# Prologue reordered: last look-ahead tile after KT and QT, first left-half normalisation split into two tile pairs, bias scaling issued earlier

A Trainium2 kernel in raw Bass, reviewed for correctness before it was run.

## The reference

~~~python
import numpy as np
import jax
import jax.numpy as jnp
def _softmax(x, axis=-1):
    return jax.nn.softmax(x, axis=axis)
def _gelu(x):
    return jax.nn.gelu(x, approximate=True)
def _silu(x):
    return jax.nn.silu(x)
def _sigmoid(x):
    return jax.nn.sigmoid(x)
def _layernorm(x, axis=-1, eps=1e-05):
    m = jnp.mean(x, axis=axis, keepdims=True)
    v = jnp.var(x, axis=axis, keepdims=True)
    return (x - m) / jnp.sqrt(v + eps)
def _scatter_add(tgt, idx, src, axis=0):
    return tgt.at[idx].add(src)
def _segment_sum(src, seg, n):
    return jax.ops.segment_sum(src, seg, n)
kernel_name = 'mk_macaron_d1_jaxref_r4_767e16'
def setup_inputs(seed: int=0):
    np.random.seed(seed)
    _w = jnp.asarray
    def _L0_attn_setup():
        import jax, jax.numpy as jnp
        import numpy as np
        EMBED = 256
        HEADS = 16
        key = jax.random.key(seed)
        ks = jax.random.split(key, 6)
        N, S = (1, 1024)
        half = EMBED // 2
        x = jax.random.normal(ks[0], (N, S, EMBED), dtype=jnp.float32)
        Wq = jax.random.normal(ks[1], (half, half), dtype=jnp.float32) * 0.02
        Wk = jax.random.normal(ks[2], (half, half), dtype=jnp.float32) * 0.02
        Wv = jax.random.normal(ks[3], (half, half), dtype=jnp.float32) * 0.02
        Wo = jax.random.normal(ks[4], (EMBED, half), dtype=jnp.float32) * 0.02
        bo = jnp.zeros((EMBED,), dtype=jnp.float32)
        return {'x': x, 'Wq': Wq, 'Wk': Wk, 'Wv': Wv, 'Wo': Wo, 'bo': bo}
    _L0_attn_in = _L0_attn_setup()
    def _L0_ffn_setup():
        import jax, jax.numpy as jnp
        import numpy as np
        B, N, D = (4, 512, 256)
        SPARSITY = 0.01
        key = jax.random.key(seed)
        k1, k2, k3 = jax.random.split(key, 3)
        x = jax.random.normal(k1, (B, N, D), dtype=jnp.float32)
        spatial = jax.random.normal(k2, (D, D), dtype=jnp.float32) * 0.02
        freq = jnp.fft.fft(spatial, axis=-1)
        k = int(D * SPARSITY)
        mag = jnp.abs(freq)
        kth = jax.lax.top_k(mag, k)[0][:, -1:]
        w_sparse = jnp.where(mag >= kth, freq, 0.0 + 0j)
        bias = jax.random.normal(k3, (D,), dtype=jnp.float32) * 0.01
        return {'x': x, 'w_freq_real': jnp.real(w_sparse).astype(jnp.float32), 'w_freq_imag': jnp.imag(w_sparse).astype(jnp.float32), 'bias': bias}
    _L0_ffn_in = _L0_ffn_setup()
    _d = {'L0_attn_x': _L0_attn_in['x'], 'L0_attn_Wq': _L0_attn_in['Wq'], 'L0_attn_Wk': _L0_attn_in['Wk'], 'L0_attn_Wv': _L0_attn_in['Wv'], 'L0_attn_Wo': _L0_attn_in['Wo'], 'L0_attn_bo': _L0_attn_in['bo'], 'L0_ffn_w_freq_real': _L0_ffn_in['w_freq_real'], 'L0_ffn_w_freq_imag': _L0_ffn_in['w_freq_imag'], 'L0_ffn_bias': _L0_ffn_in['bias']}
    _x0 = _d['L0_attn_x']
    _d['L0_attn_x'] = jax.random.normal(jax.random.fold_in(jax.random.key(seed), 1), (8, 512, 256), dtype=_x0.dtype)
    del _x0
    return _d
def reference(L0_attn_x, L0_attn_Wq, L0_attn_Wk, L0_attn_Wv, L0_attn_Wo, L0_attn_bo, L0_ffn_w_freq_real, L0_ffn_w_freq_imag, L0_ffn_bias):
    def _L0_attn_ref(x, Wq, Wk, Wv, Wo, bo):
        import jax, jax.numpy as jnp
        import numpy as np
        EMBED = 256
        HEADS = 16
        N, S, E = x.shape
        H = HEADS
        Dh = E // 2 // H
        scale = float(E // H) ** 0.5
        left = x[..., :E // 2]
        q = (left @ Wq.T).reshape(N, S, H, Dh)
        k = (left @ Wk.T).reshape(N, S, H, Dh)
        v = (left @ Wv.T).reshape(N, S, H, Dh)
        energy = jnp.einsum('nqhd,nkhd->nqkh', q, k)
        att = jax.nn.softmax(energy / scale, axis=2)
        out = jnp.einsum('nqkh,nkhd->nqhd', att, v)
        out = out.reshape(N, S, E // 2)
        return out @ Wo.T + bo
    def _L0_ffn_ref(x, w_freq_real, w_freq_imag, bias):
        import jax, jax.numpy as jnp
        import numpy as np
        B, N, D = (4, 512, 256)
        SPARSITY = 0.01
        w = jax.lax.complex(w_freq_real, w_freq_imag)
        x_freq = jnp.fft.fft(x, axis=-1)
        y_freq = jnp.einsum('bnd,do->bno', x_freq, w)
        y = jnp.real(jnp.fft.ifft(y_freq, axis=-1))
        return y + bias
    x = L0_attn_x
    x = x + 0.5 * _L0_ffn_ref(_layernorm(x, axis=-1), L0_ffn_w_freq_real, L0_ffn_w_freq_imag, L0_ffn_bias)
    x = x + _L0_attn_ref(_layernorm(x, axis=-1), L0_attn_Wq, L0_attn_Wk, L0_attn_Wv, L0_attn_Wo, L0_attn_bo)
    x = x + 0.5 * _L0_ffn_ref(_layernorm(x, axis=-1), L0_ffn_w_freq_real, L0_ffn_w_freq_imag, L0_ffn_bias)
    return x
_drawn_inputs = setup_inputs
def setup_inputs(seed=0):
    import zlib
    import numpy as np
    out = dict(_drawn_inputs(seed))
    spreads = {'L0_attn_bo': (0.0, 0.1)}
    factors = {'L0_attn_Wq': 8.0,
     'L0_attn_Wk': 8.0,
     'L0_attn_Wv': 8.0,
     'L0_attn_Wo': 8.0,
     'L0_ffn_bias': 6.884}
    for name, (base, spread) in spreads.items():
        noise = np.random.default_rng([zlib.crc32(name.encode()), seed]).standard_normal(out[name].shape)
        drawn = base * np.exp(spread * noise) if base else spread * noise
        out[name] = jnp.asarray(drawn.astype(out[name].dtype))
    for name, factor in factors.items():
        out[name] = (out[name] * factor).astype(out[name].dtype)
    return out
~~~

## The kernel before

This version passed the check below.

Parts that the change does not touch are left out, as marked.

~~~python
import concourse.bass as bass
from concourse import mybir
from contextlib import ExitStack
import math
F32 = mybir.dt.float32
F32R = mybir.dt.float32r
BF16 = mybir.dt.bfloat16
I32 = mybir.dt.int32
ALU = mybir.AluOpType
ACT = mybir.ActivationFunctionType
AX = mybir.AxisListType
B, S, E = 8, 512, 256
H, Dh = 16, 8
HD = H * Dh
P = 128
T = S // P
C = E // P
PARTS = 2
TERMS = PARTS * PARTS
ROWS = TERMS * Dh
LANES = P // ROWS
SLOTS = H // LANES
ROW_SIGNALS = 16 * 2 * PARTS
EPS = 1e-5
SCORE_SCALE = 1.0 / float(E // H) ** 0.5
SAFE_SCORE = 60.0
SAFE_PRODUCT = (SAFE_SCORE / SCORE_SCALE) ** 2 / 1.05
NORM_POWER = -0.5
QUADS = 16
PAIRS = 2 * QUADS
PRING = 4
SRING = 3
HALF = E // 2 + 1
COL = 32
DEN = 2 * Dh
LEFT, RIGHT = 0, 1
STEADY = {0: [("F2_3", -2, LEFT), ("F1_0a", 2, RIGHT)], 1: [("F1_0", 2, RIGHT)],
          2: [("WO_0", -1, LEFT), ("WO_1", -1, RIGHT)], 3: [("WO_2", -1, LEFT), ("WO_3", -1, RIGHT)],
          4: [("KT_0", 1, RIGHT), ("F1_1a", 2, LEFT)], 5: [("F1_1", 2, LEFT), ("V_0", 1, RIGHT)],
          6: [("KT_1", 1, RIGHT), ("F1_2a", 2, LEFT)], 7: [("F1_2", 2, LEFT), ("V_1", 1, RIGHT)], 8: [("QT_0", 1, RIGHT)],
          9: [("QT_1", 1, RIGHT), ("F1_3a", 2, LEFT)], 10: [("F1_3", 2, LEFT)],
          11: [("N", 1, RIGHT), ("F2_0a", -1, LEFT)], 12: [("F2_0", -1, LEFT), ("F2_1a", -1, RIGHT)], 13: [("F2_1", -1, RIGHT)],
          14: [("F2_2a", -1, LEFT), ("F2_2", -1, LEFT)], 15: [("F2_3a", -1, LEFT)]}
FIRST = {**STEADY, 0: [("F1_0a", 2, LEFT), ("F1_0", 2, LEFT)], 1: [("F1_1a", 2, LEFT), ("F1_1", 2, LEFT)],
         4: [("F1_2a", 2, LEFT)], 5: [("F1_2", 2, LEFT), ("V_0", 1, RIGHT)], 6: [("QT_0", 1, RIGHT)], 7: [("QT_1", 1, RIGHT)],
         8: [("F1_3a", 2, LEFT)], 9: [("F1_3", 2, LEFT)], 10: [("V_1", 1, RIGHT)]}
BEGIN = {3: [("LT", 1, LEFT)], 4: [("KT_0", 1, RIGHT), ("F1_0a", 2, LEFT)], 5: [("F1_0", 2, LEFT), ("QT_0", 1, RIGHT)],
         6: [("KT_1", 1, RIGHT), ("F1_1a", 2, LEFT)], 7: [("F1_1", 2, LEFT), ("QT_1", 1, RIGHT)],
         8: [("F1_2a", 2, LEFT), ("F1_2", 2, LEFT)], 9: [("V_0", 1, RIGHT), ("F1_3a", 2, LEFT)],
         10: [("F1_3", 2, LEFT), ("N", 1, RIGHT)], 11: [("V_1", 1, RIGHT)],
         13: [("LT", 2, LEFT)], 14: [("KT_0", 2, RIGHT)], 15: [("KT_1", 2, RIGHT)]}
LATE = {0: [("F2_3", -2, LEFT)],
        2: [("WO_0", -1, LEFT), ("WO_1", -1, RIGHT)], 3: [("WO_2", -1, LEFT), ("WO_3", -1, RIGHT)],
        4: [("KT_0", 1, RIGHT)], 5: [("KT_1", 1, RIGHT)], 6: [("QT_0", 1, RIGHT)], 7: [("QT_1", 1, RIGHT)],
        8: [("V_0", 1, RIGHT)], 9: [("V_1", 1, RIGHT), ("F2_0a", -1, LEFT)], 10: [("F2_0", -1, LEFT), ("N", 1, RIGHT)],
        11: [("F2_1a", -1, LEFT)], 12: [("F2_1", -1, LEFT)],
        13: [("F2_2a", -1, LEFT)], 14: [("F2_2", -1, LEFT)], 15: [("F2_3a", -1, LEFT)]}
END = {0: [("F2_3", -2, LEFT)],
       2: [("WO_0", -1, LEFT), ("WO_1", -1, RIGHT)], 3: [("WO_2", -1, LEFT), ("WO_3", -1, RIGHT)],
       9: [("F2_0a", -1, LEFT)], 10: [("F2_0", -1, LEFT)], 11: [("F2_1a", -1, LEFT)], 12: [("F2_1", -1, LEFT)],
       13: [("F2_2a", -1, LEFT)], 14: [("F2_2", -1, LEFT)], 15: [("F2_3a", -1, LEFT), ("F2_3", -1, LEFT)]}
AHEAD_QUADS = 2
AHEAD_EXPS = 2 * AHEAD_QUADS
GUARD_STEPS = 6
PROLOGUE, EPILOGUE = -1, B
def slots_of(it):
    if it == PROLOGUE:
        ahead = [(f"F1_{t}", 2) for t in range(T)]
        jobs = [(f"F1_{t}", 1) for t in range(T)] + [("LT", 1)] + ahead + [("KT", 1), ("QT", 1), ("N", 1)]
        return {s: [(name, d, LEFT)] for s, (name, d) in enumerate(jobs)}
    if it == EPILOGUE:
        jobs = [[("WO_0", -1, LEFT), ("WO_1", -1, RIGHT)], [("WO_2", -1, LEFT), ("WO_3", -1, RIGHT)]]
        return dict(enumerate(jobs + [[(f"F2_{t}", -1, LEFT)] for t in range(T)]))
    table = {0: BEGIN, 1: FIRST, B - 2: LATE, B - 1: END}.get(it, STEADY)
    return {s: [(name, d, half) for name, d, half in jobs if it + d < B] for s, jobs in table.items()}
ALL_JOBS = [(it, s, name, it + d, half) for it in range(PROLOGUE, EPILOGUE + 1)
            for s, jobs in sorted(slots_of(it).items()) for name, d, half in jobs]
HALF_OF = {(name, b): half for _, _, name, b, half in ALL_JOBS}
ORDER = [(it, s, name, b) for it, s, name, b, _ in ALL_JOBS if name[-1] != "a"]
INDEX = {(name, b): n for n, (_, _, name, b) in enumerate(ORDER)}
PROLOGUE_JOBS = [(name, b) for it, _, name, b, _ in ALL_JOBS if it == PROLOGUE]
AHEAD = [(f"F1_{t}", 1) for t in range(T)]
READY = [(name, b) for _, _, name, b, _ in ALL_JOBS if (name, b) not in AHEAD]
def guard_slot(it):
    return 13 if 0 < it < B - 2 else 12
def evac_count(name, b):
    return INDEX[name, b] + 1
def last_count(kind, b):
    return evac_count(kind if b == 0 else f"{kind}_1", b)
def ready_count(name, b):
    return READY.index((name, b)) + 1
def jobs_at(it, s):
    return [(name, b) for at, slot, name, b, _ in ALL_JOBS if (at, slot) == (it, s)]
def evacuated_at(it, s):
    return [(name, b) for name, b in jobs_at(it, s) if name[-1] != "a"]
def slot_of(name, b):
    return next((it, s) for it, s, other, at, _ in ALL_JOBS if (other, at) == (name, b))
def count_of_slots_to(it, s):
    return len([1 for at, slot, _, _ in ORDER if (at, slot) <= (it, s)])
def quad_units(s):
    g, par, kt = s // 8, (s % 8) // 4, s % 4
    return g, par, kt, [8 * g + 2 * j + par for j in range(LANES)]
def place(h):
    return (h % 8) // 2, 2 * (h // 8) + h % 2
POWERS = [(-math.log(2.0)) ** k / math.factorial(k) for k in range(8)]
SLOT_MM = 3 * LANES
SLOT_TAKEN = 1 + LANES + 1 + 2 * LANES
SLOT_ALONE = 2 * LANES + len(POWERS) + 3
TILE_MM = SLOTS * SLOT_MM + 2
TILE_TAKEN = SLOTS * SLOT_TAKEN + 2
EXACT_MM = T * TILE_MM
EXACT_TAKEN = T * TILE_TAKEN
EXACT_ALONE = T * SLOTS * SLOT_ALONE
WHOLE = float(3 << 22) + 127.0
def build_macaron(nc, x, x_t, wq_t, wk_t, wv_t, wo_rows, bo, w_re, w_im, bias, cos_var, sin_tab, ident_in,
# ... lines 116 to 119 left out
    q_scr = nc.dram_tensor("q_scr", [PARTS, LANES * Dh, SLOTS, S], F32, kind="Internal").ap()
    k_scr = nc.dram_tensor("k_scr", [PARTS, LANES * Dh, SLOTS, S], F32, kind="Internal").ap()
    left_scr = nc.dram_tensor("left_scr", [P // 32, 32, HD // 32, T * 32], F32, kind="Internal").ap()
    x2_scr = nc.dram_tensor("x2_scr", [P // 32, 32, E // 32, T * 32], F32, kind="Internal").ap()
    ctx = ExitStack()
    with ctx:
        def sb(name, shape, dt=F32):
            return ctx.enter_context(nc.sbuf_tensor(name, shape, dt))
        def sem(name):
            return ctx.enter_context(nc.semaphore(name))
# ... lines 130 to 169 left out
        QS = [sb(f"QS{i}", [P, SLOTS, S]) for i in range(2)]
        KS = [sb(f"KS{i}", [P, SLOTS, S]) for i in range(2)]
        VS = [sb(f"VS{i}", [P, T, H, COL]) for i in range(2)]
# ... lines 173 to 194 left out
        scores = [ctx.enter_context(nc.psum_tensor(f"scores{i}", [P, 2, S], F32)) for i in range(SRING)]
        ot = ctx.enter_context(nc.psum_tensor("ot", [P, S], F32))
        misc = ctx.enter_context(nc.psum_tensor("misc", [P, S], F32))
# ... lines 198 to 204 left out
        row_ready = sem("row_ready")
        first_k_set = sem("first_k_set")
        first_set = sem("first_set")
        late_rows_in = sem("late_rows_in")
        ident_loaded = sem("ident_loaded")
        small_loaded = sem("small_loaded")
        late_loaded = sem("late_loaded")
        x_loaded = [sem(f"x_loaded{i}") for i in range(2)]
        xt_loaded = [sem(f"xt_loaded{i}") for i in range(2)]
        bias_loaded = sem("bias_loaded")
        consts_set = sem("consts_set")
        bias_set = sem("bias_set")
        ffn_mm = sem("ffn_mm")
        ffn_copied = sem("ffn_copied")
        ffn_summed = sem("ffn_summed")
        misc_ready = sem("misc_ready")
        evacuated = sem("evacuated")
        stats_done = [sem(f"stats_done{i}") for i in range(3)]
        mv_done = [sem(f"mv_done{i}") for i in range(3)]
        veps_done = [sem(f"veps_done{i}") for i in range(3)]
        rstd_done = [sem(f"rstd_done{i}") for i in range(3)]
        normed = sem("normed")
        ahead_ready = sem("ahead_ready")
        left_turned = sem("left_turned")
        left_stored = sem("left_stored")
        left_loaded = sem("left_loaded")
        x2_turned = sem("x2_turned")
        x2_stored = sem("x2_stored")
        xT_loaded = sem("xT_loaded")
        xb_done = sem("xb_done")
        x2b_done = sem("x2b_done")
        qp_step = sem("qp_step")
        kp_step = sem("kp_step")
        sq_done = sem("sq_done")
        x2_begun = sem("x2_begun")
        q_stored = sem("q_stored")
        k_stored = sem("k_stored")
        rows_loaded = sem("rows_loaded")
        guard_step = sem("guard_step")
        guarded = sem("guarded")
        second_set = sem("second_set")
        waking_set = sem("waking_set")
        norms_set = sem("norms_set")
# ... lines 248 to 264 left out
        def half_bank(bank):
            return bank[:, 0:C * HALF].rearrange("p (c e) -> p c e", c=C)
        def bank_of(name, b):
            if (name, b) in AHEAD:
# ... lines 269 to 293 left out
        def _(sp):
            def load_x(b):
                wait(sp, evacuated, evac_count("F1_3", b - 2) if b >= 2 else 0)
                sp.dma_start(x_in[b % 2][:, :, :].rearrange("p t e -> p (t e)"), x_v[b]).then_inc(x_loaded[b % 2], 16)
                sp.dma_start(xT_in[b % 2][:, :, :], xt_v[b]).then_inc(xt_loaded[b % 2], 16)
            def first_rows():
                sp.wait_ge(evacuated, last_count("KT", 0))
                store_k(sp)
                sp.wait_ge(evacuated, last_count("QT", 0))
                store_q(sp)
                sp.wait_ge(k_stored, 16)
# ... lines 305 to 309 left out
            def k_out(b):
                sp.wait_ge(evacuated, last_count("KT", b))
                if b == 1:
                    sp.wait_ge(late_rows_in, ROW_SIGNALS)
                wait(sp, rows_loaded, ROW_SIGNALS * (b - 1))
                store_k(sp)
            def k_in(b, part=slice(None)):
                wait(sp, quad_done, QUADS * (b - 1))
                sp.wait_ge(k_stored, 16 * (b + 1))
                for n in range(PARTS)[part]:
                    k_rows(sp, b % 2, slice(0, SLOTS), n, rows_loaded)
            def q_out(b):
                sp.wait_ge(evacuated, last_count("QT", b))
                store_q(sp)
            def q_in(b, part=slice(None)):
                sp.wait_ge(q_stored, 16 * (b + 1))
                for n in range(PARTS)[part]:
# ... lines 327 to 332 left out
            def xT_in_from(b):
                wait(sp, evacuated, evac_count("F2_3", b - 1) if b else 0)
                sp.wait_ge(x2_stored, 16 * (b + 1))
                sp.dma_start(xT[:, :, :, :, :].rearrange("p c g t s -> p c g (t s)"),
# ... lines 337 to 348 left out
            def store_out(b, i):
                sp.wait_ge(evacuated, evac_count(f"F2_{2 * i + 1}", b))
                sp.dma_start(out_v[b][:, 2 * i * E:2 * (i + 1) * E],
                             x_out[:, 2 * i:2 * i + 2, :].rearrange("p t e -> p (t e)")).then_inc(out_stored, 16)
            def store_last_out(b):
                for t in range(T):
                    sp.wait_ge(evacuated, evac_count(f"F2_{t}", b))
                    sp.dma_start(out_v[b][:, t * E:(t + 1) * E], x_out[:, t, :]).then_inc(out_stored, 16)
            sp.dma_start(wre_sb[:, :, :], w_re.rearrange("(c p) e -> p c e", p=P)).then_inc(re_loaded, 16)
# ... lines 358 to 395 left out
            sp.wait_ge(out_stored, 32 * (B - 1) + 16 * T)
        @block.gpsimd
        def _(pool):
            nc.gpsimd.memset(power[:, :], NORM_POWER).then_inc(consts_set, 1)
            for i in range(2):
                nc.gpsimd.memset(VS[i][:, :, :, :], 0.0).then_inc(consts_set, 1)
            nc.gpsimd.memset(v_slot[:, :, :, Dh:2 * Dh], 1.0).then_inc(v_ones, 1)
            pool.wait_ge(consts_set, 3)
            for i in range(2):
                for par in range(2):
                    nc.gpsimd.memset(VS[i][:, :, par::2, DEN + Dh * par:DEN + Dh * (par + 1)], 1.0).then_inc(consts_set, 1)
            def rstd_of(k, count, tiles=slice(0, T)):
                to = rstd[k][(count - 1) % len(rstd[k])]
                pool.wait_ge(mv_done[k], count)
                nc.gpsimd.tensor_scalar(veps[k][:, tiles], mv[k][:, tiles, 1], EPS, None, ALU.add).then_inc(veps_done[k], 1)
                pool.wait_ge(veps_done[k], count)
                nc.gpsimd.tensor_tensor(to[:, tiles], veps[k][:, tiles], power[:, tiles], ALU.pow).then_inc(rstd_done[k], 1)
            def add_row(dst, src, row, done, tiles=slice(0, T)):
                nc.gpsimd.tensor_tensor(dst[:, tiles, :], src[:, tiles, :],
                                        row[:, :].unsqueeze(1).to_broadcast([P, tiles.stop - tiles.start, E]),
                                        ALU.add).then_inc(done, 1)
            def square(parts, sq, step, b):
                pool.wait_ge(step, 2 * (b + 1))
                nc.gpsimd.tensor_tensor(sq[:, :], parts[:, 0, :], parts[:, 0, :], ALU.mult).then_inc(sq_done, 1)
            def add_rows(dst, src, row, done):
                nc.gpsimd.tensor_tensor(dst[:, 0:2, :], src[:, 0:2, :], row[:, :].unsqueeze(1).to_broadcast([P, 2, E]), ALU.add)
                add_row(dst, src, row, done, slice(2, T))
            def end_of(b):
                pool.wait_ge(evacuated, evac_count(f"WO_{T - 1}", b))
                wait(pool, out_stored, 32 * b)
                add_rows(x_out, x2, half_bias, x2b_done)
            def begin_x2(b):
                pool.wait_ge(evacuated, evac_count("F1_3", b))
                pool.wait_ge(guarded, b + 1)
                if b >= 1:
                    pool.wait_ge(x2_turned, b)
                    pool.wait_ge(x2b_done, b)
                add_rows(x2, x1[b % 3], bo_sb, x2_begun)
            def next_x(b):
                rstd_of(0, b + 1)
                add_rows(x_in[b % 2], x_in[b % 2], half_bias, xb_done)
            rstd_of(0, 1)
            pool.wait_ge(bias_set, 1)
            pool.wait_ge(x_loaded[0], 16)
            add_row(x1[0], x_in[0], half_bias, early_biased, slice(0, 1))
            add_row(x1[0], x_in[0], half_bias, early_biased, slice(1, 2))
            add_row(x1[0], x_in[0], half_bias, xb_done, slice(2, T))
            pool.wait_ge(x_loaded[1], 16)
            add_rows(x1[1], x_in[1], half_bias, xb_done)
            rstd_of(1, 1)
            rstd_of(0, 2)
            square(kp, sq_k, kp_step, 0)
            square(qp, sq_q, qp_step, 0)
            rstd_of(1, 2)
            next_x(2)
            pool.wait_ge(late_loaded, 32)
            begin_x2(0)
            rstd_of(1, 3)
            next_x(3)
            for it in range(1, B):
                end_of(it - 1)
                rstd_of(2, it)
                begin_x2(it)
                if it + 2 < B:
                    rstd_of(1, it + 3)
                if it + 3 < B:
                    next_x(it + 3)
            pool.wait_ge(out_stored, 32 * (B - 1))
            for i in range(2):
                pool.wait_ge(evacuated, evac_count(f"WO_{2 * i + 1}", B - 1))
                add_row(x_out, x2, half_bias, x2b_done, slice(2 * i, 2 * i + 2))
            for i in range(2):
                rstd_of(2, B + i, slice(2 * i, 2 * i + 2))
        @block.scalar
        def _(act):
            act.dma_start(cos_var_sb[:, :, :], cos_var.rearrange("(c p) e -> p c e", p=P)).then_inc(re_loaded, 16)
            act.dma_start(sin_sb[:, :, :], sin_tab.rearrange("(c p) e -> p c e", p=P)).then_inc(im_loaded, 16)
            act.dma_start(bias_raw[:, :], bias.partition_broadcast(P)).then_inc(bias_loaded, 16)
            act.wait_ge(waking_set, 1)
            nc.scalar.activation(probs[0][:, 0, 0:32], waking[:, 0:32], ACT.Exp, scale=SCORE_SCALE)
            for piece, bank, copy in ((1, scores[0][:, 0], even[0]), (3, scores[1][:, 0], even[1])):
                act.wait_ge(ffn_mm, piece)
                nc.scalar.copy(copy[:, :, :], half_bank(bank)).then_inc(ffn_copied, 1)
            for piece, bank, copy in ((5, scores[0][:, 0], even[2]), (6, scores[0][:, 1], odd)):
                act.wait_ge(ffn_mm, piece)
                nc.scalar.mul(copy[:, :, :], half_bank(bank), 0.5 / E).then_inc(ffn_copied, 1)
            act.wait_ge(bias_loaded, 16)
            nc.scalar.mul(half_bias[:, :], bias_raw[:, :], 0.5).then_inc(bias_set, 1)
            act.wait_ge(pick_loaded, 16)
            nc.scalar.copy(pick[:, :, :, :, :].rearrange("p n s i r -> p (n s i r)").bitcast(F32R),
                           pick_raw[:, :, :, :, :].rearrange("p n s i r -> p (n s i r)")).then_inc(pick_set, 1)
            for name, parts, step in (("KT", kp, kp_step), ("QT", qp, qp_step)):
                act.wait_ge(misc_ready, ready_count(name, 0))
                nc.scalar.copy(parts[:, 0, :].bitcast(F32R), bank_of(name, 0)).then_inc(step, 2)
            act.wait_ge(first_v_ready, 1)
            act.wait_ge(consts_set, 7)
            for r in range(2):
                last = nc.scalar.copy(VS[0][:, :, r::2, Dh * r:Dh * (r + 1)],
                                      first_v_bank.rearrange("p (t h r d) -> p t h r d", t=T, r=2, d=Dh)[:, :, :, r, :])
            last.then_inc(first_set, 1)
            act.wait_ge(row_ready, 2)
            nc.scalar.copy(QS[0][:, 0, :].bitcast(F32R), row_banks[1]).then_inc(first_set, 1)
            def square(parts, sq, step, b):
                act.wait_ge(step, 2 * (b + 1))
                nc.scalar.activation(sq[:, :], parts[:, 0, :], ACT.Square).then_inc(sq_done, 1)
            for u in range(PAIRS * B):
                it, s = divmod(u, PAIRS)
                if it + 1 < B:
                    if s == (2 * 7 if it == B - 2 else 2 * 8):
                        square(kp, sq_k, kp_step, it + 1)
                    if s == (2 * 11 if 1 < it < B - 2 else 2 * 9):
                        square(qp, sq_q, qp_step, it + 1)
                act.wait_ge(scores_ready, u // 2 + 1)
                wait(act, quad_done, (u - PRING) // 2 + 1)
                nc.scalar.activation(probs[u % PRING][:, :, :], scores[u % SRING][:, :, :], ACT.Exp,
                                     scale=SCORE_SCALE).then_inc(exp_done, 1)
            for i in range(2):
                act.wait_ge(lastT_ready, i + 1)
                nc.scalar.copy(xT[:, :, :, 2 * i:2 * i + 2, :].rearrange("p c g t s -> p (c g) (t s)"),
                               scores[0][:, i, :].rearrange("p (k s) -> p k s", s=2 * 32)).then_inc(lastT_copied, 1)
        @block.tensor
        def _(pe):
            mm = nc.tensor.matmul
            def spectral(bank, lhsT, rhs, step=1):
                for m in range(C):
                    cols = slice(m, None, C) if step == C else slice(m * P, (m + 1) * P)
                    for c in range(C):
                        last = mm(bank[:, m * HALF:(m + 1) * HALF], lhsT[:, c, cols], rhs[:, c, :],
# ... lines 524 to 536 left out
            def transpose_x2(bank, i):
# ... lines 538 to 541 left out
                return last
            def by_columns(dst, terms, parts=None):
                for c in range(len(terms)) if parts is None else parts:
                    weights, rhs = terms[c]
# ... lines 546 to 550 left out
            def job(name, b):
# ... lines 552 to 577 left out
                elif kind in ("QT", "KT"):
                    if b < 3:
                        pe.wait_ge(evacuated, evac_count("LT", b))
                    else:
                        pe.wait_ge(left_loaded, 16 * (b - 2))
# ... lines 583 to 645 left out
            def guard(b, taken):
# ... lines 647 to 677 left out
                with pe.Else():
                    pe.sem_inc(exact_ready, EXACT_MM)
            def run_jobs(it, s):
                for name, b in jobs_at(it, s):
                    job(name, b)
# ... lines 683 to 699 left out
            pe.wait_ge(pick_set, 1)
            pe.wait_ge(evacuated, evac_count("KT", 0))
            first_rows(0)
            pe.wait_ge(evacuated, evac_count("QT", 0))
            first_rows(1)
            job("N", 0)
            pe.wait_ge(evacuated, evac_count("F1_3", 1))
            score_quad(0, 0)
            first_rows(2)
            pe.wait_ge(evacuated, evac_count("N", 0))
            first_rows(3)
            score_quad(0, 1)
            guard(0, evac_count("N", 0))
            pe.wait_ge(late_loaded, 32)
            for it in range(B):
                for s in range(QUADS):
# ... lines 716 to 721 left out
                    if it == 0 and 0 < s < 3:
                        keep_awake(1, misc[:, :])
                    run_jobs(it, s)
                    value_quad(it, s)
                    if s == guard_slot(it) and it + 1 < B:
                        guard(it + 1, count_of_slots_to(it, s))
            keep_awake(8, scores[0][:, 0, :])
            def last_transposes(i):
                pe.wait_ge(evacuated, evac_count(f"WO_{2 * i + 1}", B - 1))
                transpose_x2(scores[0][:, i, :], i).then_inc(lastT_ready, 1)
            for t in range(T):
                job(f"WO_{t}", B - 1)
            for i in range(2):
                last_transposes(i)
            for t in range(T):
                job(f"F2_{t}", B - 1)
        @block.vector
        def _(dve):
            def norm_stats(k, src, t, last):
                ins = nc.vector.bn_stats(stats[k][:, t, :], src[:, t, :])
                if last:
                    ins.then_inc(stats_done[k], 1)
            def norm_moments(k, count, tiles=range(T)):
                dve.wait_ge(stats_done[k], count)
                for t in tiles:
                    last = nc.vector.bn_aggr(mv[k][:, t, :], stats[k][:, t, :])
                last.then_inc(mv_done[k], 1)
            def norm0_stats(b, tiles=range(T)):
                dve.wait_ge(x_loaded[b % 2], 16 * (b // 2 + 1))
                for t in tiles:
                    norm_stats(0, x_in[b % 2], t, t == T - 1)
            def left_half(b, tiles=range(T)):
                dve.wait_ge(rstd_done[1], b + 1)
                for t in tiles:
                    last = nc.vector.tensor_scalar(lh[:, t, :], x1[b % 3][:, t, 0:HD], mv[1][:, t, 0:1],
                                                   rstd[1][0][:, t:t + 1], ALU.subtract, ALU.mult)
                if tiles[-1] == T - 1:
                    last.then_inc(normed, 1)
            def turn_left(b):
                dve.wait_ge(normed, b + 1)
                wait(dve, left_stored, 16 * (b - 3))
                nc.vector.transpose(left_blocks[:, :, :, :].rearrange("p k t s -> p k (t s)"),
                                    lh[:, :, :].rearrange("p t (f k) -> p k t f", k=HD // 32)).then_inc(left_turned, 1)
            def turn_x2(b, i):
                dve.wait_ge(evacuated, evac_count(f"WO_{2 * i + 1}", b))
                wait(dve, x2_stored, 16 * b)
                last = nc.vector.transpose(x2_blocks[:, :, 2 * i:2 * i + 2, :],
                                           x2[:, 2 * i:2 * i + 2, :].rearrange("p t (f k) -> p k t f", k=E // 32))
                if i:
                    last.then_inc(x2_turned, 1)
            def split(bank, parts, step, stored, b, half=None):
                wait(dve, sq_done, 2 * b)
                wait(dve, stored, 16 * b)
                cols = slice(0, S) if half is None else slice(half * E, (half + 1) * E)
                if half is not None:
                    nc.vector.tensor_copy(parts[:, 0, cols].bitcast(F32R), bank).then_inc(step, 1)
                dve.wait_ge(step, 2 * b + (2 if half is None else half + 1))
                nc.vector.tensor_tensor(parts[:, 1, cols].bitcast(F32R), bank, parts[:, 0, cols],
                                        ALU.subtract).then_inc(evacuated, 1)
            def take_x1(tile, b, i):
                dve.wait_ge(rstd_done[0], b + 1)
                wait(dve, x2_begun, b - 2)
                biased = x1[b] if b < 2 else x_in[b % 2]
                return nc.vector.scalar_tensor_tensor(x1[b % 3][:, i, :], tile, rstd[0][b % 2][:, i:i + 1], biased[:, i, :],
                                                      ALU.mult, ALU.add)
            def evacuate(name, b):
                n, bank, tile = INDEX[name, b], bank_of(name, b), half_of(name, b)
                if (name, b) in AHEAD:
# ... lines 790 to 799 left out
                elif kind == "WO":
                    dve.wait_ge(x2_begun, b + 1)
                    nc.vector.tensor_tensor(x2[:, i, :], tile, x2[:, i, :], ALU.add).then_inc(evacuated, 1)
                elif kind == "F2":
                    part = i // 2 if b == B - 1 else 0
                    dve.wait_ge(rstd_done[2], b + 1 + part)
                    dve.wait_ge(x2b_done, b + 1 + part)
                    nc.vector.scalar_tensor_tensor(x_out[:, i, :], tile, rstd[2][0][:, i:i + 1], x_out[:, i, :],
                                                   ALU.mult, ALU.add).then_inc(evacuated, 1)
                elif name == "LT":
                    nc.vector.tensor_copy(leftT[b % 2][:, :].rearrange("p (g t s) -> p t g s", g=P // 32, t=T),
# ... lines 811 to 823 left out
                elif name == "N":
# ... lines 825 to 836 left out
                    dve.wait_ge(guard_step, GUARD_STEPS * b + 5)
                    nc.vector.tensor_scalar(safe[:, :], worst[:, :], SAFE_PRODUCT, None, ALU.is_le).then_inc(guard_step, 1)
            def take_values(b, g):
                dve.wait_ge(quad_done, QUADS * b + 8 * (g + 1))
# ... lines 841 to 873 left out
            def guard(b):
                dve.wait_ge(guard_step, GUARD_STEPS * (b + 1))
                small = dve.value_load(safe[0:1, 0:1], min_val=0, max_val=1)
                with dve.If(small == 0):
# ... lines 878 to 884 left out
                    with dve.Fori(0, T) as t:
# ... lines 886 to 920 left out
                        row = x1[b % 3][:, bass.ds(t, 1), :].rearrange("p o e -> p (o e)")
                        nc.vector.tensor_tensor(row, misc[:, 0:E], row, ALU.add).then_inc(exact_taken, 1)
                    nc.vector.memset(QS[b % 2][:, :, :].bitcast(I32), 0)
                    for r in range(2):
# ... lines 925 to 930 left out
                with dve.Else():
                    dve.sem_inc(exact_step, EXACT_ALONE)
                    dve.sem_inc(exact_taken, EXACT_TAKEN)
                    dve.sem_inc(guarded, 1)
            def run_jobs(it, s):
                for name, b in evacuated_at(it, s):
                    evacuate(name, b)
                for name, b in evacuated_at(it, s):
                    kind, i = name[:2], int(name[-1]) if "_" in name else 0
                    if kind == "F1":
                        for t in ([i - 1] if i else []) + ([i] if i == T - 1 else []):
                            dve.wait_ge(evacuated, evac_count(f"F1_{t}", b))
                            norm_stats(1, x1[b % 3], t, t == T - 1)
                        if i == T - 1:
                            norm_moments(1, b + 1)
                    elif kind == "WO" and i % 2:
                        turn_x2(b, i // 2)
            def last_jobs():
                b = B - 1
                for t in range(T):
                    evacuate(f"WO_{t}", b)
                for i in range(2):
                    tiles = range(2 * i, 2 * i + 2)
                    dve.wait_ge(evacuated, evac_count(f"WO_{2 * i + 1}", b))
                    for t in tiles:
                        norm_stats(2, x2, t, t == tiles[-1])
                    norm_moments(2, b + 1 + i, tiles)
                for t in range(T):
                    evacuate(f"F2_{t}", b)
            def fold(dst, cosines, sines, low, high, pieces, copies):
                dve.wait_ge(ffn_mm, pieces)
                dve.wait_ge(ffn_copied, copies)
                nc.vector.tensor_tensor(dst[:, :, 0:HALF], cosines[:, :, :], sines, low).then_inc(ffn_summed, 1)
                nc.vector.tensor_tensor(dst[:, :, HALF:E], cosines[:, :, HALF - 2:0:-1], sines[:, :, HALF - 2:0:-1],
                                        high).then_inc(ffn_summed, 1)
            nc.vector.memset(waking[:, :].bitcast(I32), 0).then_inc(waking_set, 1)
            nc.vector.memset(norms[:, :], 0.0).then_inc(norms_set, 1)
            fold(are_t, even[0], half_bank(scores[0][:, 1]), ALU.add, ALU.subtract, 2, 1)
            dve.wait_ge(ffn_mm, 3)
            nc.vector.memset(cos_var_sb[0:1, 0, :], 1.0).then_inc(row0_set, 1)
            fold(aim_t, even[1], half_bank(scores[1][:, 1]), ALU.subtract, ALU.add, 4, 2)
            norm0_stats(0)
            norm_moments(0, 1)
            fold(half_ffn, even[2], odd[:, :, :], ALU.subtract, ALU.add, 6, 4)
            for s in range(T):
                run_jobs(PROLOGUE, s)
            norm0_stats(1)
            left_half(0)
            norm_moments(0, 2)
            run_jobs(PROLOGUE, T)
            for t in range(T):
                evacuate(f"F1_{t}", 1)
            run_jobs(PROLOGUE, 2 * T + 1)
            run_jobs(PROLOGUE, 2 * T + 2)
            dve.wait_ge(row_ready, 1)
            nc.vector.tensor_copy(KS[0][:, 0, :].bitcast(F32R), row_banks[0]).then_inc(first_k_set, 1)
            run_jobs(PROLOGUE, 2 * T + 3)
            for n, rows in ((2, KS[0][:, 1, :]), (3, QS[0][:, 1, :])):
                dve.wait_ge(row_ready, n + 1)
                nc.vector.tensor_copy(rows.bitcast(F32R), row_banks[n]).then_inc(second_set, 1)
            dve.wait_ge(evacuated, evac_count(f"F1_{T - 1}", 1))
            for t in range(T):
                norm_stats(1, x1[1], t, t == T - 1)
            norm_moments(1, 2)
            guard(0)
            left_half(1)
            norm0_stats(2)
            norm_moments(0, 3)
            for it in range(B):
                for s in range(QUADS):
                    run_jobs(it, s)
                    if s == 7:
                        take_values(it, 0)
                    if s == 15:
                        take_values(it, 1)
                    if s == 12:
                        normalize(it, 0)
                    if s == 0 and it >= 1:
                        normalize(it - 1, 1)
                    if it >= 1:
# ... lines 1011 to 1013 left out
                        if s == 5:
                            for t in range(2, T):
                                norm_stats(2, x2, t, t == T - 1)
                            norm_moments(2, it)
                    if it + 2 < B:
                        if s == 12:
                            left_half(it + 2, range(0, 2))
                        if s == (13 if it else 12):
                            left_half(it + 2, range(2, T))
                            if it:
                                turn_left(it + 2)
                    if it + 3 < B:
                        if s == 6:
                            norm0_stats(it + 3, range(0, 2))
                        if s == 8:
                            norm0_stats(it + 3, range(2, T))
# ... lines 1030 to 1034 left out
def kernel(L0_attn_x, L0_attn_Wq, L0_attn_Wk, L0_attn_Wv, L0_attn_Wo, L0_attn_bo,
# ... lines 1036 to 1084 left out
    args = [nc.dram_tensor(n, a.shape, mybir.dt.from_np(a.dtype), kind="ExternalInput").ap()
            for n, a in arrays.items()]
    out = nc.dram_tensor("out", (B, S, E), F32, kind="ExternalOutput").ap()
# ... lines 1088 to 1091 left out
~~~

## The change

The change shortens the serial prologue before the first score quad. Batch 0's second normalisation is split, so tiles 0 and 1 get their moments and reciprocal deviations without waiting for tile 3 to be evacuated. Four new semaphores, `first_stats`, `first_mv`, `first_veps` and `first_rstd`, carry the early half. The bias is scaled sooner, batch 1's input statistics fill DVE gaps, and F1_3 of batch 1 moves behind KT and QT so the first K and Q rows start earlier.

~~~diff
--- before.py
+++ after.py
@@ -65,9 +65,9 @@
 PROLOGUE, EPILOGUE = -1, B
 def slots_of(it):
     if it == PROLOGUE:
         ahead = [(f"F1_{t}", 2) for t in range(T)]
-        jobs = [(f"F1_{t}", 1) for t in range(T)] + [("LT", 1)] + ahead + [("KT", 1), ("QT", 1), ("N", 1)]
+        jobs = [(f"F1_{t}", 1) for t in range(T)] + [("LT", 1)] + ahead[:-1] + [("KT", 1), ("QT", 1), ahead[-1], ("N", 1)]
         return {s: [(name, d, LEFT)] for s, (name, d) in enumerate(jobs)}
     if it == EPILOGUE:
         jobs = [[("WO_0", -1, LEFT), ("WO_1", -1, RIGHT)], [("WO_2", -1, LEFT), ("WO_3", -1, RIGHT)]]
         return dict(enumerate(jobs + [[(f"F2_{t}", -1, LEFT)] for t in range(T)]))
@@ -222,8 +222,12 @@
         stats_done = [sem(f"stats_done{i}") for i in range(3)]
         mv_done = [sem(f"mv_done{i}") for i in range(3)]
         veps_done = [sem(f"veps_done{i}") for i in range(3)]
         rstd_done = [sem(f"rstd_done{i}") for i in range(3)]
+        first_stats = sem("first_stats")
+        first_mv = sem("first_mv")
+        first_veps = sem("first_veps")
+        first_rstd = sem("first_rstd")
         normed = sem("normed")
         ahead_ready = sem("ahead_ready")
         left_turned = sem("left_turned")
         left_stored = sem("left_stored")
@@ -433,17 +437,21 @@
                 add_rows(x2, x1[b % 3], bo_sb, x2_begun)
             def next_x(b):
                 rstd_of(0, b + 1)
                 add_rows(x_in[b % 2], x_in[b % 2], half_bias, xb_done)
-            rstd_of(0, 1)
             pool.wait_ge(bias_set, 1)
             pool.wait_ge(x_loaded[0], 16)
             add_row(x1[0], x_in[0], half_bias, early_biased, slice(0, 1))
             add_row(x1[0], x_in[0], half_bias, early_biased, slice(1, 2))
+            rstd_of(0, 1)
             add_row(x1[0], x_in[0], half_bias, xb_done, slice(2, T))
             pool.wait_ge(x_loaded[1], 16)
             add_rows(x1[1], x_in[1], half_bias, xb_done)
-            rstd_of(1, 1)
+            pool.wait_ge(first_mv, 1)
+            nc.gpsimd.tensor_scalar(veps[1][:, 0:2], mv[1][:, 0:2, 1], EPS, None, ALU.add).then_inc(first_veps, 1)
+            pool.wait_ge(first_veps, 1)
+            nc.gpsimd.tensor_tensor(rstd[1][0][:, 0:2], veps[1][:, 0:2], power[:, 0:2], ALU.pow).then_inc(first_rstd, 1)
+            rstd_of(1, 1, slice(2, T))
             rstd_of(0, 2)
             square(kp, sq_k, kp_step, 0)
             square(qp, sq_q, qp_step, 0)
             rstd_of(1, 2)
@@ -475,13 +483,13 @@
             nc.scalar.activation(probs[0][:, 0, 0:32], waking[:, 0:32], ACT.Exp, scale=SCORE_SCALE)
             for piece, bank, copy in ((1, scores[0][:, 0], even[0]), (3, scores[1][:, 0], even[1])):
                 act.wait_ge(ffn_mm, piece)
                 nc.scalar.copy(copy[:, :, :], half_bank(bank)).then_inc(ffn_copied, 1)
+            act.wait_ge(bias_loaded, 16)
+            nc.scalar.mul(half_bias[:, :], bias_raw[:, :], 0.5).then_inc(bias_set, 1)
             for piece, bank, copy in ((5, scores[0][:, 0], even[2]), (6, scores[0][:, 1], odd)):
                 act.wait_ge(ffn_mm, piece)
                 nc.scalar.mul(copy[:, :, :], half_bank(bank), 0.5 / E).then_inc(ffn_copied, 1)
-            act.wait_ge(bias_loaded, 16)
-            nc.scalar.mul(half_bias[:, :], bias_raw[:, :], 0.5).then_inc(bias_set, 1)
             act.wait_ge(pick_loaded, 16)
             nc.scalar.copy(pick[:, :, :, :, :].rearrange("p n s i r -> p (n s i r)").bitcast(F32R),
                            pick_raw[:, :, :, :, :].rearrange("p n s i r -> p (n s i r)")).then_inc(pick_set, 1)
             for name, parts, step in (("KT", kp, kp_step), ("QT", qp, qp_step)):
@@ -750,9 +758,10 @@
                 dve.wait_ge(x_loaded[b % 2], 16 * (b // 2 + 1))
                 for t in tiles:
                     norm_stats(0, x_in[b % 2], t, t == T - 1)
             def left_half(b, tiles=range(T)):
-                dve.wait_ge(rstd_done[1], b + 1)
+                if b or tiles[-1] == T - 1:
+                    dve.wait_ge(rstd_done[1], b + 1)
                 for t in tiles:
                     last = nc.vector.tensor_scalar(lh[:, t, :], x1[b % 3][:, t, 0:HD], mv[1][:, t, 0:1],
                                                    rstd[1][0][:, t:t + 1], ALU.subtract, ALU.mult)
                 if tiles[-1] == T - 1:
@@ -971,21 +980,39 @@
             fold(aim_t, even[1], half_bank(scores[1][:, 1]), ALU.subtract, ALU.add, 4, 2)
             norm0_stats(0)
             norm_moments(0, 1)
             fold(half_ffn, even[2], odd[:, :, :], ALU.subtract, ALU.add, 6, 4)
-            for s in range(T):
-                run_jobs(PROLOGUE, s)
-            norm0_stats(1)
-            left_half(0)
+            norm0_stats(1, range(0, 2))
+            def first_x1(t):
+                dve.wait_ge(evacuated, evac_count(f"F1_{t}", 0))
+                return nc.vector.bn_stats(stats[1][:, t, :], x1[0][:, t, :])
+            evacuate("F1_0", 0)
+            evacuate("F1_1", 0)
+            first_x1(0)
+            evacuate("F1_2", 0)
+            first_x1(1).then_inc(first_stats, 1)
+            dve.wait_ge(first_stats, 1)
+            for t in range(2):
+                last = nc.vector.bn_aggr(mv[1][:, t, :], stats[1][:, t, :])
+            last.then_inc(first_mv, 1)
+            evacuate("F1_3", 0)
+            first_x1(2)
+            first_x1(3).then_inc(stats_done[1], 1)
+            norm_moments(1, 1, range(2, T))
+            dve.wait_ge(first_rstd, 1)
+            left_half(0, range(0, 2))
+            norm0_stats(1, range(2, T))
+            left_half(0, range(2, T))
             norm_moments(0, 2)
-            run_jobs(PROLOGUE, T)
-            for t in range(T):
+            evacuate("LT", 0)
+            for t in range(T - 1):
                 evacuate(f"F1_{t}", 1)
-            run_jobs(PROLOGUE, 2 * T + 1)
-            run_jobs(PROLOGUE, 2 * T + 2)
+            evacuate("KT", 0)
+            evacuate("QT", 0)
+            evacuate(f"F1_{T - 1}", 1)
             dve.wait_ge(row_ready, 1)
             nc.vector.tensor_copy(KS[0][:, 0, :].bitcast(F32R), row_banks[0]).then_inc(first_k_set, 1)
-            run_jobs(PROLOGUE, 2 * T + 3)
+            evacuate("N", 0)
             for n, rows in ((2, KS[0][:, 1, :]), (3, QS[0][:, 1, :])):
                 dve.wait_ge(row_ready, n + 1)
                 nc.vector.tensor_copy(rows.bitcast(F32R), row_banks[n]).then_inc(second_set, 1)
             dve.wait_ge(evacuated, evac_count(f"F1_{T - 1}", 1))
~~~

## The check

The check is the build for the chip, then a run in the instruction-level simulator with its race detector on. The run must end, and the outputs must be finite and agree with the reference within bounds. The ways it can end:

A. it passes
B. a data race: two accesses to the same memory (SBUF, PSUM or DRAM) that nothing orders, a PSUM bank conflict among them
C. a semaphore race: a wait that different increments can meet, or an increment or clear that is not ordered with a wait and can change what the wait sees
D. deadlock or hang: instructions wait on each other for ever, whether the build finds the cycle, the simulator stops, or the run times out
E. NaN or inf turns up in an output or on the way
F. wrong values: finite, but they differ from the reference by more than the check allows
G. a read of memory that was never written or still holds another tile's data, or an access out of bounds
H. the build refuses the kernel: no space, an operand or instruction that the hardware rules do not allow, or a check of the builder such as low-precision accumulation
I. the chip stops the program with an error

## The review, before the run

**Order of `evacuated`.** The new job list gives F1_0..3 of batch 0 counts 1–4, LT 5, F1_0..2 of batch 1 counts 6–8, KT 9, QT 10, F1_3 of batch 1 count 11, and N 12. The explicit DVE calls evacuate in exactly that order. The prologue total stays 12, so later counts and `guard(0, evac_count("N", 0))` do not move. `READY` leaves the look-ahead jobs out, so KT, QT and N keep ready counts 6, 7 and 8. The look-ahead jobs stay in order among themselves.

**First normalisation.**
- `first_x1(t)` waits for `evacuated` ≥ t+1 before it reads `x1[0]`.
- `first_x1(1)` signals `first_stats`. In-order completion covers tile 0, as in the old `norm_stats`.
- `bn_aggr` on tiles 0 and 1 signals `first_mv`. Pool then runs add, `first_veps`, pow, `first_rstd`.
- `first_x1(3)` supplies the single `stats_done[1]` increment. `norm_moments(1, 1, range(2, T))` supplies the single `mv_done[1]`, and `rstd_of(1, 1, slice(2, T))` the single `rstd_done[1]`.
- The two column ranges of `mv[1]`, `veps[1]` and `rstd[1][0]` are disjoint.
- `left_half(0, range(0, 2))` skips `rstd_done[1]` but sits behind `first_rstd`, which also orders its reads of `mv[1]`.
- Only the second half signals `normed`. For b ≥ 1 the condition still waits.

The Trainium skill's VectorE page says a same-engine read-after-write needs a semaphore. Each new one has it.

**Deadlock.** Pool needs `bias_set`, both `x_loaded` signals, `mv_done[0]` and `first_mv` to reach `first_rstd`. DVE produces both moments before it waits there. `rstd_of(0, 2)` needs `norm_moments(0, 2)`, which follows `left_half(0)`, and Pool has already served that. ACT's earlier bias step waits only for its own earlier DMA, so `ffn_copied` 3 and 4 still arrive. `load_x(1)` has no evacuation wait. F1_3 of batch 1 is evacuated before DVE waits for `row_ready`, so `load_x(3)`, now waiting for 11, cannot close a cycle.

**Reuse.**
- `norm_moments(0, 2)` overwrites `mv[0]` after the F1 evacuations have waited for `rstd_done[0]`.
- `norm_moments(1, 2)` overwrites `mv[1]` after `rstd_done[1]` and LT.
- `x_in[1]` and `xT_in[1]` are reloaded only after F1_3 of batch 1.

**Least trusted: two places.**

First, `norm0_stats(1, range(0, 2))` rewrites `stats[0]`, which `norm_moments(0, 1)` read. Previously the F1 evacuations stood between them, waiting for `rstd_done[0]`, which is downstream of `mv_done[0]`. Now only the last `fold` does, and its waits are not downstream of that read. This is a write after a read on the same in-order engine, with two whole tensor operations between, and no value can be lost. It fails only if the detector demands a semaphore even there. Pool's `pool.wait_ge(x2b_done, b)` shows such care elsewhere.

Second, `first_rows(0)` and `first_rows(1)` wait for KT (9) and QT (10). These used to imply that F1_3 of batch 1 had left PSUM and no longer do. If a row bank or N's bank were that tile's bank, PE would write under a DVE read. The bank map is not shown. The retained `pe.wait_ge(evacuated, evac_count("F1_3", 1))` directly before `score_quad(0, 0)` points to look-ahead tiles in `scores[0]`, with rows elsewhere. `first_rows(2)` and `first_rows(3)` follow that quad, which fits.

**Numerics, shapes, space.** The per-tile arithmetic is unchanged. Slices `0:2` and `2:T` cover all four tiles, nothing is read before its write, and no tensor is added.

Chances: A 66%, B 20%, C 2%, D 6%, E 1%, F 2%, G 1%, H 1%, I 1%.

Forecast: A

## The result

The version failed with a data race.

~~~text
RaceCondition: Single-core race (core 0)
WRITE(stats0) without proper synchronization with prior op READ(stats0) which is DVE instruction #12, but this WRITE is only synchronized with DVE instructions through #11.
Prior Instruction I-5038 : DVE BNStatsAggregate wait:S[stats_done0]>=1 out=[dt.float32@mv0_set:[[8, 128], [1, 2]]] in=[dt.float32@stats0_set:[[24, 128], [1, 6]]] 
Current Instruction I-5047 : DVE BNStats wait:S[x_loaded1]>=16 out=[dt.float32@stats0_set:[[24, 128], [1, 6]]] in=[dt.float32@x_in1_set:[[1024, 128], [1, 256]]] 
~~~

## The repair

A later version passed the same check. Against the failing version:

~~~diff
--- before.py
+++ after.py
@@ -975,18 +975,19 @@
             nc.vector.memset(waking[:, :].bitcast(I32), 0).then_inc(waking_set, 1)
             nc.vector.memset(norms[:, :], 0.0).then_inc(norms_set, 1)
             fold(are_t, even[0], half_bank(scores[0][:, 1]), ALU.add, ALU.subtract, 2, 1)
             dve.wait_ge(ffn_mm, 3)
             nc.vector.memset(cos_var_sb[0:1, 0, :], 1.0).then_inc(row0_set, 1)
             fold(aim_t, even[1], half_bank(scores[1][:, 1]), ALU.subtract, ALU.add, 4, 2)
             norm0_stats(0)
             norm_moments(0, 1)
             fold(half_ffn, even[2], odd[:, :, :], ALU.subtract, ALU.add, 6, 4)
+            dve.wait_ge(mv_done[0], 1)
             norm0_stats(1, range(0, 2))
             def first_x1(t):
                 dve.wait_ge(evacuated, evac_count(f"F1_{t}", 0))
                 return nc.vector.bn_stats(stats[1][:, t, :], x1[0][:, t, :])
             evacuate("F1_0", 0)
             evacuate("F1_1", 0)
             first_x1(0)
             evacuate("F1_2", 0)
             first_x1(1).then_inc(first_stats, 1)
~~~

## Why

**The fault.** `stats[0]` is reused on the Vector engine with no semaphore between the last reads and the next writes. After the change the order is:

- `norm0_stats(0)` writes `stats[0]` and signals `stats_done[0]`.
- `norm_moments(0, 1)` waits for that signal, reads `stats[0]` with four `bn_aggr` instructions and signals `mv_done[0]` on the last.
- `fold(half_ffn, ...)` runs two `tensor_tensor` instructions.
- `norm0_stats(1, range(0, 2))` writes tiles 0 and 1 of `stats[0]` again. Its only wait is `dve.wait_ge(x_loaded[b % 2], 16 * (b // 2 + 1))`.

**The arithmetic.** Count the Vector instructions from one, leaving waits out:

- The two opening memsets are #1 and #2.
- The first `fold` is #3 and #4, the `cos_var_sb` memset is #5, and the second `fold` is #6 and #7.
- The four `bn_stats` of `norm0_stats(0)` are #8 to #11.
- The four `bn_aggr` are #12 to #15.

So #12 is the first aggregate, which reads tile 0. The message prints it with `wait:S[stats_done0]>=1`, the wait at the head of `norm_moments`. `stats_done[0]` is signalled by #11, so that wait accounts for "only synchronized with DVE instructions through #11". The later `fold` waits on `ffn_mm` and `ffn_copied` and the load wait on `x_loaded[1]` do not raise that figure, by the tool's own statement. The flagged write carries `wait:S[x_loaded1]>=16`, which is what `norm0_stats` emits for b = 1.

The call with `range(2, T)` carries the same wait, but it stands after waits on `evacuated` values that later Vector instructions signal. The flagged write therefore belongs to the first call.

**Why the earlier version passed.** There `norm0_stats(1)` followed `run_jobs(PROLOGUE, s)` for all four F1 jobs of batch 0. Those runs contain `dve.wait_ge(evacuated, evac_count(f"F1_{t}", b))`, which waits on increments made by Vector instructions after #15. The reads of `stats[0]` were thereby ordered before the new writes, although no line was there for that purpose. `take_x1` also waits for `rstd_done[0]`, which Pool signals only after waiting for `mv_done[0]`. Moving half of the statistics ahead of the F1 jobs dropped both orders.

**The repair.** It is one line, `dve.wait_ge(mv_done[0], 1)`, placed after the last `fold` and before `norm0_stats(1, range(0, 2))`. `mv_done[0]` is signalled by #15, so the wait covers #12 and also #13, which reads tile 1, the other tile rewritten early. This adds a real completion edge between reader and writer and hides nothing from the checker. Whether the hardware needs that edge is a separate question.

**Lines not involved.** The repair leaves these untouched, and the repaired version passes with them:

- the new job order with `ahead[-1]` after QT;
- `first_stats`, `first_mv`, `first_veps` and `first_rstd`;
- the condition in `left_half`;
- the earlier `half_bias` step;
- the moved `rstd_of(0, 1)`.

**Not settled.** The report names one pair only. That the write of tile 1 against #13 would be reported too follows from the same count, but is not run. The cost of the added wait is not shown.

## On a chip

Harm on a chip is unlikely but not shown either way: the Trainium skill's VectorE page says the next operation waits for the pipeline to empty, though one that is not held starts earlier, and what it measured as unsafe without a semaphore is a read after a write, not a write after a read. In the code three more aggregates and two `tensor_tensor` instructions stand between the flagged read and the write, so the objection probably comes from the checker alone. No chip run is shown.

## The review in hindsight

The review found the exact pair and the reason the old order was lost, and listed it first among its least trusted places. It then chose A at 66% against B at 20%.

The step that went wrong is "This is a write after a read on the same in-order engine, with two whole tensor operations between, and no value can be lost." That answers whether the data would come out right. The check asks whether a semaphore orders the two accesses, and the next sentence, "It fails only if the detector demands a semaphore even there," left that question unanswered.

The code held a hint. In `begin_x2`, `pool.wait_ge(x2b_done, b)` stands before Pool rewrites `x2`. `x2b_done` is signalled by Pool's own `add_rows(x_out, x2, half_bias, x2b_done)`, which reads `x2`. That is a same-engine wait guarding a write after a read, in a version that passed. The review cited the line as a sign of "care" and did not weigh it as a hint that the check may want such a wait, though a wait in a passing version does not by itself show that it is required.

Counting would also have helped. The last wait on a Vector-signalled semaphore visible before the new write is `stats_done[0]`, signalled one instruction before the first aggregate.

## What to carry to other kernels

When an instruction that refills a scratch buffer is moved earlier, list the waits it used to stand behind; the order for the reuse may have come from a wait written for something else. Program order on the Vector engine did not satisfy this race detector for a write after a read. Find the semaphore that the last reader, or a later compute instruction of its engine, signals and check that the new writer waits for it, directly or through a chain, or that an explicit drain of that engine stands between.
